# A change to a kernel

A Trainium2 kernel in raw Bass. Each change is traced through the code before it is run; then its result is given, and at the end why.

## The inputs

From the reference program:

~~~python
kernel_name = 'mk_cond_seq_d1_seqx_r2_3b6518'
_drawn_inputs = setup_inputs
def setup_inputs(seed: int=0):
    np.random.seed(seed)
    _w = jnp.asarray
    def _rec_inputs():
        import jax
        import jax.numpy as jnp
        _rk = jax.random.key(seed)
        x = -0.000125 + 0.9999 * jax.random.normal(jax.random.fold_in(_rk, 1), (4, 1024, 1024), jnp.float32)
        _lenS = 1024 - jax.random.randint(jax.random.fold_in(_rk, 7), (4,), 0, max(1, 1024 // 4) + 1, jnp.int32)
        _lenS2 = 1024 - jax.random.randint(jax.random.fold_in(_rk, 8), (4,), 0, max(1, 1024 // 4) + 1, jnp.int32)
        cond_2048 = 0.00782532 + 1.00527 * jax.random.normal(jax.random.fold_in(_rk, 11), (4, 1024), jnp.float32)
        return (x, cond_2048)
    x, cond_2048 = _rec_inputs()
    def _L0_cond_setup():
        import jax, jax.numpy as jnp
        import numpy as np
        B, T, LATENT, FFN, TEMB = (4, 2048, 128, 512, 1024)
        D = 8 * LATENT
        LN_EPS = 1e-05
        def _layernorm(h, g, b):
            mu = jnp.mean(h, axis=-1, keepdims=True)
            var = jnp.mean(jnp.square(h - mu), axis=-1, keepdims=True)
            return (h - mu) * jax.lax.rsqrt(var + LN_EPS) * g + b
        key = jax.random.key(seed)
        ks = jax.random.split(key, 12)
        s1 = 1.0 / np.sqrt(LATENT)
        s2 = 1.0 / np.sqrt(FFN)
        sd = 1.0 / np.sqrt(D)
        st = 1.0 / np.sqrt(TEMB)
        return {'x': jax.random.normal(ks[0], (B, T, D), dtype=jnp.float32), 'emb': jax.random.normal(ks[1], (B, TEMB), dtype=jnp.float32), 'W1': jax.random.uniform(ks[2], (8, LATENT, FFN), jnp.float32, -s1, s1), 'b1': jax.random.uniform(ks[3], (8, FFN), jnp.float32, -s1, s1), 'W2': jax.random.uniform(ks[4], (8, FFN, LATENT), jnp.float32, -s2, s2), 'b2': jax.random.uniform(ks[5], (8, LATENT), jnp.float32, -s2, s2), 'emb_W': jax.random.uniform(ks[6], (TEMB, 2 * D), jnp.float32, -st, st), 'emb_b': jax.random.uniform(ks[7], (2 * D,), jnp.float32, -st, st), 'ln_g': jnp.ones((D,), jnp.float32), 'ln_b': jnp.zeros((D,), jnp.float32), 'out_W': jax.random.uniform(ks[8], (D, D), jnp.float32, -sd, sd), 'out_b': jax.random.uniform(ks[9], (D,), jnp.float32, -sd, sd)}
    _L0_cond_all = _L0_cond_setup()
    _L0_cond_in = {k: v for k, v in _L0_cond_all.items() if k in ('W1', 'b1', 'W2', 'b2', 'emb_W', 'emb_b', 'ln_g', 'ln_b', 'out_W', 'out_b')}
    del _L0_cond_all
    return {'x': x, 'cond_2048': cond_2048, 'L0_cond_W1': _L0_cond_in['W1'], 'L0_cond_b1': _L0_cond_in['b1'], 'L0_cond_W2': _L0_cond_in['W2'], 'L0_cond_b2': _L0_cond_in['b2'], 'L0_cond_emb_W': _L0_cond_in['emb_W'], 'L0_cond_emb_b': _L0_cond_in['emb_b'], 'L0_cond_ln_g': _L0_cond_in['ln_g'], 'L0_cond_ln_b': _L0_cond_in['ln_b'], 'L0_cond_out_W': _L0_cond_in['out_W'], 'L0_cond_out_b': _L0_cond_in['out_b']}
def setup_inputs(seed=0):
    import zlib
    import numpy as np
    out = dict(_drawn_inputs(seed))
    spreads = {'L0_cond_ln_g': (1.0, 0.2), 'L0_cond_ln_b': (0.0, 0.1)}
    factors = {'L0_cond_emb_b': 6.371, 'L0_cond_out_b': 3.407}
    for name, (base, spread) in spreads.items():
        noise = np.random.default_rng([zlib.crc32(name.encode()), seed]).standard_normal(out[name].shape)
        drawn = base * np.exp(spread * noise) if base else spread * noise
        out[name] = jnp.asarray(drawn.astype(out[name].dtype))
    for name, factor in factors.items():
        out[name] = (out[name] * factor).astype(out[name].dtype)
    return out
~~~

## The kernel

This version passes the check below.

~~~python
from contextlib import ExitStack
import concourse.bass as bass
from concourse import mybir
P = 128
F32 = mybir.dt.float32
F32R = mybir.dt.float32r
ALU = mybir.AluOpType
ACT = mybir.ActivationFunctionType
BANK = 512
LN_EPS = 1e-5
def cond_ffn_program(nc, x, cond, W1, b1, W2, b2, emb_W, emb_b, ln_g, ln_b, out_W, out_b, out):
    B, T, D = x.shape
    G, L, FF = W1.shape
    C = FF // P
    KE = cond.shape[1] // P
    NE = emb_W.shape[1] // P
    TA = T
    SUB = TA // P
    NA = B * T // TA
    TB = BANK
    H = TA // TB
    NB = B * T // TB
    SB = TB // P
    K = G * C
    assert L == P and D == G * L and TA == 2 * BANK and D == 2 * BANK and G % 2 == 0 and C == 4
    y_scratch = nc.dram_tensor("y_scratch", [NB, P, G, TB], F32, kind="Internal").ap()
    R_B1 = 0
    R_B2 = R_B1 + G * C
    R_EB = R_B2 + G
    R_G = R_EB + NE
    R_B = R_G + G
    R_C = R_B + G
    ROWS = R_C + B * KE
    assert ROWS <= P
    with ExitStack() as ctx:
        def sb(name, shape, dt=F32, scope=ctx):
            return scope.enter_context(nc.sbuf_tensor(name, shape, dt))
        def sem(name):
            return ctx.enter_context(nc.semaphore(name))
        psum = ctx.enter_context(nc.psum_tensor("psum", [P, 8, BANK], F32))
        oW_hi = sb("oW_hi", [P, G, D], F32R)
        oW_lo = sb("oW_lo", [P, G, D], F32R)
        ident = sb("ident", [P, P])
        cols = sb("cols", [P, ROWS])
        ones_r = sb("ones_r", [P, P], F32R)
        eps = sb("eps", [P, 1])
        stat = sb("stat", [P, TB])
        sum_hi = sb("sum_hi", [P, TB], F32R)
        sum_lo = sb("sum_lo", [P, TB], F32R)
        cond_silu = sb("cond_silu", [P, KE, 32])
        emb_rows = sb("emb_rows", [P, BANK])
        vec_rows = emb_rows[:, 0:P]
        emb = sb("emb", [P, NE, B])
        mod_a = sb("mod_a", [P, B, G])
        mod_c = sb("mod_c", [P, B, G])
        mod_t = sb("mod_t", [P, B, G])
        with ExitStack() as a:
            W = sb("W", [P, G, 4, FF], F32R, a)
            xT_hi = sb("xT_hi", [P, 2, TA], F32R, a)
            xT_lo = sb("xT_lo", [P, 2, TA], F32R, a)
            g_raw = sb("g_raw", [P, 2, TA], F32, a)
            g_hi = sb("g_hi", [P, 2, TA], F32R, a)
            g_lo = sb("g_lo", [P, 2, TA], F32R, a)
            xT_raw = sb("xT_raw", [P, TA], F32, a)
            xin = sb("xin", [P, 2, SUB, P], F32, a)
            y_stage = sb("y_stage", [P, 2, TA], F32, a)
            wraw = sb("wraw", [P, 2, 2 * FF], F32, a)
            assert D == 2 * FF == KE * P
        with ExitStack() as b:
            yb0 = sb("yb0", [P, G, TB], F32, b)
            sq0 = sb("sq0", [P, G, TB], F32, b)
            s_hi0 = sb("s_hi0", [P, G, TB], F32R, b)
            sq = sb("sq", [P, G, TB], F32, b)
            yb1 = sb("yb1", [P, G, TB], F32, b)
            s_hi1 = sb("s_hi1", [P, G, TB], F32R, b)
            s_lo1 = sb("s_lo1", [P, G, TB], F32R, b)
            res = sb("res", [P, 2, D], F32, b)
            out_b_all = sb("out_b_all", [P, D], F32, b)
        with ExitStack() as b:
            sb("below_s_lo0", [P, G, TB], F32, b)
            s_lo0 = sb("s_lo0", [P, G, TB], F32R, b)
        yb = (yb0, yb1)
        s_hi = (s_hi0, s_hi1)
        s_lo = (s_lo0, s_lo1)
        W1_HI, W1_LO, W2_HI, W2_LO = range(4)
        HG = G // 2
        sp_waits = sem("sp_waits")
        ident_zeroed = sem("ident_zeroed")
        ident_ready = sem("ident_ready")
        vec_landed = sem("vec_landed")
        vec_turned = sem("vec_turned")
        cols_ready = sem("cols_ready")
        ones_set = sem("ones_set")
        ones_ready = sem("ones_ready")
        wraw_landed = [sem(f"wraw_landed{s}") for s in range(2)]
        w_hi_done = sem("w_hi_done")
        w_split0 = sem("w_split0")
        aw_hi_done = sem("aw_hi_done")
        pw_split = sem("pw_split")
        silu_cond_done = sem("silu_cond_done")
        cond_zeroed = sem("cond_zeroed")
        emb_landed = sem("emb_landed")
        emb_chunk = sem("emb_chunk")
        emb_copied = sem("emb_copied")
        emb_turned = sem("emb_turned")
        mod_step = sem("mod_step")
        x_landed = [sem(f"x_landed{s}") for s in range(2)]
        xT_psum = sem("xT_psum")
        xraw_done = sem("xraw_done")
        xhi_done = sem("xhi_done")
        xlo_done = sem("xlo_done")
        s1_done = sem("s1_done")
        gelu_done = sem("gelu_done")
        ghi_done = sem("ghi_done")
        glo_done = sem("glo_done")
        s2_done = sem("s2_done")
        y_psum_free = sem("y_psum_free")
        y_staged = sem("y_staged")
        y_stored = [sem(f"y_stored{s}") for s in range(2)]
        y0_landed = sem("y0_landed")
        y0_sum = sem("y0_sum")
        y0_split = sem("y0_split")
        y0_stat = sem("y0_stat")
        y0_mean = sem("y0_mean")
        y0_centred = sem("y0_centred")
        y0_squared = sem("y0_squared")
        y0_var = sem("y0_var")
        y0_std = sem("y0_std")
        y0_rstd = sem("y0_rstd")
        y0_normed = sem("y0_normed")
        y0_silu = sem("y0_silu")
        y0_shi = sem("y0_shi")
        y0_slo = sem("y0_slo")
        y_landed = [sem(f"y_landed{s}") for s in range(2)]
        tree = sem("tree")
        sum_split = sem("sum_split")
        stat_psum = sem("stat_psum")
        centred = sem("centred")
        squared = sem("squared")
        std_done = sem("std_done")
        rstd_done = sem("rstd_done")
        normed = sem("normed")
        silu_done = sem("silu_done")
        shi_done = sem("shi_done")
        slo_done = sem("slo_done")
        proj_done = sem("proj_done")
        out_b_landed = sem("out_b_landed")
        res_landed = [sem(f"res_landed{s}") for s in range(2)]
        res_biased = sem("res_biased")
        out_ready = sem("out_ready")
        out_stored = [sem(f"out_stored{s}") for s in range(2)]
        def ring(s):
            return psum[:, 2 * s:2 * s + 2, :].rearrange("p b n -> p (b n)")
        def y_psum(s):
            return psum[:, 4 + 2 * s:6 + 2 * s, :].rearrange("p b n -> p (b n)")
        proj = [ring(0), ring(1)]
        mean_ps = psum[:, 4]
        var_ps = psum[:, 5]
        K_EMB = list(range(2, K - 2, 3))[:KE]
        K_TURN = K_EMB[-1] + 2
        K_Y0, K_MEAN, K_VAR = 8, 15, 24
        assert len(K_EMB) == KE and NE == 4 * BANK // P
        def ring_plan(last):
            uses = [("S", 0), ("S", 1)]
            for k in range(K):
                if k % C == 0 and not (last and k // C + 1 == G):
                    uses.append(("T", k // C + 1))
                if last and k in K_EMB:
                    uses.append(("E", K_EMB.index(k)))
                if last and k == K_TURN:
                    uses.append(("F", 0))
                if last and k == K_MEAN:
                    uses.append(("M", 0))
                if last and k == K_VAR:
                    uses.append(("V", 0))
                if not (last and k + 2 >= K):
                    uses.append(("S", k + 2))
            slot = {u: (j + 1) % 2 for j, u in enumerate(uses)}
            before = {u: uses[j - 2] for j, u in enumerate(uses) if j >= 2}
            return slot, before
        PLAN = {last: ring_plan(last) for last in (False, True)}
        x_cols = x.rearrange("b (s p) (g l) -> b g p s l", p=P, l=L)
        y_out = y_scratch.rearrange("(i h) p g t -> i g p h t", h=H)
        oW_rows = out_W.rearrange("(g p) n -> g p n", p=P)
        ROWS_PER_BLOCK = G // (NA - 2)
        assert ROWS_PER_BLOCK == 4 and C == 4
        def load_weights(engine, m):
            s = m % 2
            engine.dma_start(wraw[:, s, 0:FF], W1[m]).then_inc(wraw_landed[s], 16)
            engine.dma_start(wraw[:, s, FF:2 * FF].rearrange("p (c l) -> p c l", c=C),
                             W2[m].rearrange("(c p) l -> p c l", p=P)).then_inc(wraw_landed[s], 16)
        x_rows = x.rearrange("b (h s p) d -> (b h) s p d", p=P, s=SB)
        out_rows = out.rearrange("b (h s p) d -> (b h) s p d", p=P, s=SB)
        block = ctx.enter_context(nc.Block())
        @block.sync
        def _(sp):
            def wait(signal, value):
                sp.wait_ge(signal, value)
                sp.sem_inc(sp_waits, 1)
            def load_x(i, g):
                sp.dma_start(xin[:, g % 2], x_cols[i, g]).then_inc(x_landed[g % 2], 16)
            load_x(0, 0)
            for r0, v in ((R_B1, b1.rearrange("g (c p) -> (g c) p", p=P)), (R_B2, b2),
                          (R_EB, emb_b.rearrange("(n p) -> n p", p=P)),
                          (R_G, ln_g.rearrange("(n p) -> n p", p=P)),
                          (R_B, ln_b.rearrange("(n p) -> n p", p=P)),
                          (R_C, cond.rearrange("b (k p) -> (b k) p", p=P))):
                sp.dma_start(vec_rows[r0:r0 + v.shape[0], :], v).then_inc(vec_landed, 16)
            load_x(0, 1)
            def load_emb(r):
                sp.dma_start(wraw[:].rearrange("p s q -> p (s q)"), emb_W[r * P:(r + 1) * P, :]
                             ).then_inc(emb_landed, 16)
            def body(i, start, last):
                if last:
                    wait(pw_split, 2 * (2 * G - 1))
                    load_emb(0)
                for k in range(K):
                    g = k // C
                    if start and k % C == 0 and g + 2 < G:
                        if g == 0:
                            wait(w_split0, 2)
                        else:
                            wait(pw_split, 2 * g)
                        load_weights(sp, g + 2)
                    if not start and not last and k % (2 * C) == 0:
                        r = ROWS_PER_BLOCK * i - ROWS_PER_BLOCK + g // 2
                        wait(pw_split, 2 * (G - 1) - 2 + 2 * r)
                        sp.dma_start(wraw[:, (g // 2) % 2], oW_rows[r]).then_inc(wraw_landed[(g // 2) % 2], 16)
                    if k % C == 0 and not (last and g + 2 >= G):
                        wait(xT_psum, G * i + g + 1)
                        if g + 2 < G:
                            load_x(i, g + 2)
                        else:
                            load_x(i + 1, g + 2 - G)
                    if last and k in K_EMB[:-1]:
                        r = K_EMB.index(k)
                        wait(emb_chunk, r + 1)
                        load_emb(r + 1)
                    if last and k == K_Y0:
                        wait(s2_done, K * i + 2 * C)
                        for s in range(2):
                            wait(y_stored[s], 16 * (G // 2 + 1))
                        sp.dma_start(yb[0][:], y_scratch[0]).then_inc(y0_landed, 16)
                    if last and k == K - 2:
                        wait(s1_done, K * NA)
                        sp.dma_start(yb[1][:], y_scratch[1]).then_inc(y_landed[1], 16)
                    if k % C == C - 1:
                        wait(y_staged, G * i + g + 1)
                        sp.dma_start(y_out[i, g], y_stage[:, g % 2].rearrange("p (h t) -> p h t", h=H)
                                     ).then_inc(y_stored[g % 2], 16)
            body(0, True, False)
            with sp.Fori(1, NA - 1) as i:
                body(i, False, False)
            body(NA - 1, False, True)
            for s in range(2):
                wait(y_stored[s], 16 * (NA * G // 2 + 1))
            def load_res(i, t):
                sp.dma_start(res[:, t % 2], x_rows[i, t]).then_inc(res_landed[t % 2], 16)
            sp.dma_start(out_b_all[:], out_b.rearrange("(o d) -> o d", o=1).to_broadcast([P, D])
                         ).then_inc(out_b_landed, 16)
            load_res(0, 0)
            load_res(0, 1)
            wait(y0_slo, HG)
            sp.dma_start(yb[0][:], y_scratch[2]).then_inc(y_landed[0], 16)
            def window(i, w, load, last):
                for t in range(SB):
                    wait(out_ready, SB * i + t + 1)
                    sp.dma_start(out_rows[i, t], res[:, t % 2]).then_inc(out_stored[t % 2], 16)
                    if not (last and t + 2 >= SB):
                        wait(out_stored[t % 2], 16 * ((SB // 2) * i + t // 2 + 1))
                        load_res(i + (t + 2) // SB, (t + 2) % SB)
                if load:
                    s = (w + 1) % 2
                    wait(slo_done, 2 * i + 2)
                    sp.dma_start(yb[s][:], y_scratch[i + 3]).then_inc(y_landed[s], 16)
            with sp.Fori(0, NB // 2 - 2) as j:
                window(2 * j, 0, True, False)
                window(2 * j + 1, 1, True, False)
            for i in range(NB - 4, NB):
                window(i, i % 2, i + 3 < NB, i == NB - 1)
            for s in range(2):
                wait(out_stored[s], 16 * NB * SB // 2)
        @block.gpsimd
        def _(pool):
            nc.gpsimd.memset(ident[:], 0.0).then_inc(ident_zeroed, 1)
            pool.wait_ge(ident_zeroed, 1)
            nc.gpsimd.affine_select(out=ident[:], in_=ident[:], compare_op=ALU.not_equal, fill=1.0,
                                    base=0, pattern=[[-1, P]], channel_multiplier=1).then_inc(ident_ready, 1)
            def low(hi, lo, raw):
                nc.gpsimd.tensor_tensor(lo, raw, hi.bitcast(F32), ALU.subtract).then_inc(pw_split, 1)
            for m in range(1, G):
                pool.wait_ge(wraw_landed[m % 2], 32 * (m // 2 + 1))
                for j in range(2):
                    pool.wait_ge(aw_hi_done, 2 * (m - 1) + j + 1)
                    low(W[:, m, 2 * j], W[:, m, 2 * j + 1], wraw[:, m % 2, j * FF:(j + 1) * FF])
            with pool.Fori(0, G // 2) as j:
                for s in range(2):
                    pool.wait_ge(aw_hi_done, 2 * (G - 1) + 2 * j + s + 1)
                    for c in (0, FF):
                        low(oW_hi[:, 2 * j + s, c:c + FF], oW_lo[:, 2 * j + s, c:c + FF], wraw[:, s, c:c + FF])
            def split_sum(n):
                nc.gpsimd.tensor_copy(sum_hi[:], stat[:]).then_inc(y0_split, 1)
                pool.wait_ge(y0_split, 2 * n + 1)
                nc.gpsimd.tensor_tensor(sum_lo[:], stat[:], sum_hi[:].bitcast(F32), ALU.subtract
                                        ).then_inc(y0_split, 1)
            pool.wait_ge(y0_landed, 16)
            for g in range(1, G):
                if g > 1:
                    pool.wait_ge(y0_sum, g - 1)
                nc.gpsimd.tensor_tensor(stat[:], yb0[:, 0] if g == 1 else stat[:], yb0[:, g], ALU.add
                                        ).then_inc(y0_sum, 1)
            pool.wait_ge(y0_sum, G - 1)
            split_sum(0)
            pool.wait_ge(y0_mean, 1)
            for g in range(G):
                nc.gpsimd.tensor_tensor(yb0[:, g], yb0[:, g], stat[:], ALU.subtract).then_inc(y0_centred, 1)
            pool.wait_ge(y0_centred, G)
            for g in range(1, G):
                pool.wait_ge(y0_squared, g // 2 + 1)
                if g > 1:
                    pool.wait_ge(y0_sum, G - 1 + g - 1)
                nc.gpsimd.tensor_tensor(stat[:], sq0[:, 0] if g == 1 else stat[:], sq0[:, g], ALU.add
                                        ).then_inc(y0_sum, 1)
            pool.wait_ge(y0_sum, 2 * (G - 1))
            pool.wait_ge(y0_stat, 1)
            split_sum(1)
            pool.wait_ge(y0_rstd, 3)
            for g in range(G):
                nc.gpsimd.tensor_tensor(yb0[:, g], yb0[:, g], stat[:], ALU.mult).then_inc(y0_normed, 1)
            pool.wait_ge(out_b_landed, 16)
            with pool.Fori(0, NB) as i:
                for t in range(SB):
                    pool.wait_ge(res_landed[t % 2], 16 * ((SB // 2) * i + t // 2 + 1))
                    nc.gpsimd.tensor_tensor(res[:, t % 2], res[:, t % 2], out_b_all[:], ALU.add
                                            ).then_inc(res_biased, 1)
        @block.scalar
        def _(act):
            load_weights(act, 0)
            load_weights(act, 1)
            act.sem_inc(y_psum_free, 2)
            for s in range(2):
                act.sem_inc(y_stored[s], 16)
            def copy_xT(n, slot):
                act.wait_ge(xT_psum, n + 1)
                nc.scalar.copy(xT_raw[:], ring(slot)).then_inc(xraw_done, 1)
            def round_xT(n, g):
                act.wait_ge(xraw_done, n + 1)
                nc.scalar.copy(xT_hi[:, g % 2], xT_raw[:]).then_inc(xhi_done, 1)
            def gelu(m, k, slot):
                act.wait_ge(s1_done, m + 1)
                nc.scalar.activation(g_raw[:, k % 2], ring(slot), ACT.Gelu,
                                     bias=cols[:, R_B1 + k:R_B1 + k + 1]).then_inc(gelu_done, 1)
            copy_xT(0, 0)
            round_xT(0, 0)
            act.wait_ge(cols_ready, 1)
            act.wait_ge(cond_zeroed, 1)
            nc.scalar.activation(cond_silu[:, :, 0:B], cols[:, R_C:R_C + B * KE].rearrange("p (b k) -> p k b", b=B),
                                 ACT.Silu).then_inc(silu_cond_done, 1)
            nc.scalar.preload_act_table(ACT.Gelu)
            gelu(0, 0, 1)
            gelu(1, 1, 0)
            def round_group(m):
                act.wait_ge(wraw_landed[m % 2], 32 * (m // 2 + 1))
                for j in range(2):
                    nc.scalar.copy(W[:, m, 2 * j], wraw[:, m % 2, j * FF:(j + 1) * FF]).then_inc(aw_hi_done, 1)
            round_group(1)
            def stage_y(i, g):
                act.wait_ge(s2_done, K * i + C * g + C)
                act.wait_ge(y_stored[g % 2], 16 * ((G // 2) * i + g // 2 + 1))
                nc.scalar.activation(y_stage[:, g % 2], y_psum(g % 2), ACT.Identity,
                                     bias=cols[:, R_B2 + g:R_B2 + g + 1]).then_inc(y_staged, 1)
                act.wait_ge(y_staged, G * i + g + 1)
                act.sem_inc(y_psum_free, 1)
            def body(i, start, last):
                slot, _ = PLAN[last]
                for k in range(K):
                    g = k // C
                    if ("T", g + 1) in slot and k % C == 0:
                        act.wait_ge(xlo_done, G * i + g + 1)
                        copy_xT(G * i + g + 1, slot["T", g + 1])
                        round_xT(G * i + g + 1, (g + 1) % G)
                    if ("S", k + 2) in slot:
                        act.wait_ge(glo_done, K * i + k + 1)
                        gelu(K * i + k + 2, (k + 2) % K, slot["S", k + 2])
                    if last and k == K_MEAN:
                        act.wait_ge(y0_stat, 1)
                        nc.scalar.copy(stat[:], ring(slot["M", 0])[:, 0:TB]).then_inc(y0_mean, 1)
                    if last and K_MEAN + 2 <= k < K_MEAN + 6:
                        j = k - K_MEAN - 2
                        act.wait_ge(y0_centred, 2 * j + 2)
                        if j == 0:
                            act.wait_ge(s2_done, K * i + 4 * C)
                        nc.scalar.activation(sq0[:, 2 * j:2 * j + 2], yb0[:, 2 * j:2 * j + 2], ACT.Square
                                             ).then_inc(y0_squared, 1)
                    if last and k == K_VAR:
                        act.wait_ge(y0_stat, 2)
                        act.wait_ge(y0_centred, G)
                        nc.scalar.copy(stat[:], ring(slot["V", 0])[:, 0:TB]).then_inc(y0_var, 1)
                        act.wait_ge(y0_var, 1)
                        nc.scalar.activation(stat[:], stat[:], ACT.Sqrt, bias=eps[:]).then_inc(y0_std, 1)
                        nc.scalar.preload_act_table(ACT.Gelu)
                    if start and k % C == 1 and g + 2 < G:
                        round_group(g + 2)
                    if not start and not last and k % (2 * C) == C - 1:
                        r = ROWS_PER_BLOCK * i - ROWS_PER_BLOCK + g // 2
                        act.wait_ge(wraw_landed[(g // 2) % 2],
                                    32 * G // 2 + 16 * (ROWS_PER_BLOCK // 2 * i - ROWS_PER_BLOCK // 2 + g // 4 + 1))
                        nc.scalar.copy(oW_hi[:, r], wraw[:, (g // 2) % 2]).then_inc(aw_hi_done, 1)
                    if k % C == C - 1 and not (last and g == G - 1):
                        stage_y(i, g)
            body(0, True, False)
            with act.Fori(1, NA - 1) as i:
                body(i, False, False)
            body(NA - 1, False, True)
            nc.scalar.preload_act_table(ACT.Silu)
            def silu_group(s, b, g):
                return nc.scalar.activation(yb[s][:, g], yb[s][:, g], ACT.Silu,
                                            scale=mod_a[:, b, g:g + 1], bias=mod_c[:, b, g:g + 1])
            act.wait_ge(mod_step, 5)
            for g in range(G):
                if g == HG:
                    stage_y(NA - 1, G - 1)
                act.wait_ge(y0_normed, g + 1)
                silu_group(0, 0, g).then_inc(y0_silu, 1)
            def norm(i, s, b):
                for h in range(2):
                    half = slice(h * HG, (h + 1) * HG)
                    act.wait_ge(centred, 2 * i + h + 1)
                    nc.scalar.activation(sq[:, half], yb[s][:, half], ACT.Square).then_inc(squared, 1)
                nc.scalar.preload_act_table(ACT.Sqrt)
                act.wait_ge(stat_psum, 2 * i + 2)
                nc.scalar.activation(stat[:], var_ps, ACT.Sqrt, bias=eps[:]).then_inc(std_done, 1)
                nc.scalar.preload_act_table(ACT.Silu)
                for g in range(G):
                    if g % HG == 0:
                        act.wait_ge(normed, 2 * i + g // HG + 1)
                    silu_group(s, b, g).then_inc(silu_done, 1)
            with act.Fori(0, NB // 2 - 1) as j:
                norm(2 * j, 1, j)
                norm(2 * j + 1, 0, j + 1)
            norm(NB - 2, 1, NB // 2 - 1)
        @block.vector
        def _(dve):
            nc.vector.memset(stat[:, 0:P], 1.0 / D).then_inc(ones_set, 1)
            nc.vector.memset(eps[:], LN_EPS).then_inc(ones_set, 1)
            nc.vector.memset(cond_silu[:], 0.0).then_inc(cond_zeroed, 1)
            dve.wait_ge(ones_set, 2)
            nc.vector.tensor_copy(ones_r[:], stat[:, 0:P]).then_inc(ones_ready, 1)
            dve.wait_ge(wraw_landed[0], 32)
            for j in range(2):
                raw = wraw[:, 0, j * FF:(j + 1) * FF]
                nc.vector.tensor_copy(W[:, 0, 2 * j], raw).then_inc(w_hi_done, 1)
                dve.wait_ge(w_hi_done, j + 1)
                nc.vector.tensor_tensor(W[:, 0, 2 * j + 1], raw, W[:, 0, 2 * j].bitcast(F32), ALU.subtract
                                        ).then_inc(w_split0, 1)
            dve.wait_ge(vec_turned, 1)
            nc.vector.tensor_copy(cols[:], psum[:, 4, 0:ROWS]).then_inc(cols_ready, 1)
            def rest_xT(n, g):
                dve.wait_ge(xhi_done, n + 1)
                nc.vector.tensor_tensor(xT_lo[:, g % 2], xT_raw[:], xT_hi[:, g % 2].bitcast(F32),
                                        ALU.subtract).then_inc(xlo_done, 1)
            def split_gelu(m, s):
                dve.wait_ge(gelu_done, m + 1)
                nc.vector.tensor_copy(g_hi[:, s], g_raw[:, s]).then_inc(ghi_done, 1)
                dve.wait_ge(ghi_done, m + 1)
                nc.vector.tensor_tensor(g_lo[:, s], g_raw[:, s], g_hi[:, s].bitcast(F32),
                                        ALU.subtract).then_inc(glo_done, 1)
            def modulation():
                dve.wait_ge(emb_copied, KE + 1)
                nc.vector.tensor_tensor(emb[:], emb[:], cols[:, R_EB:R_EB + NE].unsqueeze(2).to_broadcast([P, NE, B]),
                                        ALU.add).then_inc(mod_step, 1)
                dve.wait_ge(mod_step, 1)
                scale = emb[:, 0:G].rearrange("p g b -> p b g")
                shift = emb[:, G:NE].rearrange("p g b -> p b g")
                g_all = cols[:, R_G:R_G + G].unsqueeze(1).to_broadcast([P, B, G])
                b_all = cols[:, R_B:R_B + G].unsqueeze(1).to_broadcast([P, B, G])
                nc.vector.tensor_scalar(mod_t[:], scale, 1.0, None, ALU.add).then_inc(mod_step, 1)
                dve.wait_ge(mod_step, 2)
                nc.vector.tensor_tensor(mod_a[:], mod_t[:], g_all, ALU.mult).then_inc(mod_step, 1)
                nc.vector.tensor_tensor(mod_c[:], mod_t[:], b_all, ALU.mult).then_inc(mod_step, 1)
                dve.wait_ge(mod_step, 4)
                nc.vector.tensor_tensor(mod_c[:], mod_c[:], shift, ALU.add).then_inc(mod_step, 1)
            rest_xT(0, 0)
            split_gelu(0, 0)
            split_gelu(1, 1)
            def body(i, last):
                slot, _ = PLAN[last]
                for k in range(K):
                    g = k // C
                    if last and k in K_EMB:
                        r = K_EMB.index(k)
                        dve.wait_ge(emb_chunk, r + 1)
                        ps = ring(slot["E", r])[:, 0:BANK]
                        if r == 0:
                            nc.vector.tensor_copy(emb_rows[:], ps).then_inc(emb_copied, 1)
                        else:
                            dve.wait_ge(emb_copied, r)
                            nc.vector.tensor_tensor(emb_rows[:], ps, emb_rows[:], ALU.add).then_inc(emb_copied, 1)
                    if last and k == K_TURN:
                        dve.wait_ge(emb_turned, 1)
                        ps = ring(slot["F", 0])[:, 0:BANK].rearrange("p (c j m) -> p j c m", c=4, j=4)
                        nc.vector.tensor_copy(emb[:].rearrange("p (j c) b -> p j c b", j=4), ps[:, :, :, 0:B]
                                              ).then_inc(emb_copied, 1)
                    if ("T", g + 1) in slot and k % C == 0:
                        rest_xT(G * i + g + 1, (g + 1) % G)
                    if ("S", k + 2) in slot:
                        dve.wait_ge(s2_done, K * i + k + 1)
                        split_gelu(K * i + k + 2, k % 2)
                    if last and k in (K_VAR + 1, K_VAR + 2, K_VAR + 3):
                        dve.wait_ge(y0_std, 1)
                        cuts = (0, 160, 336, TB)
                        piece = slice(cuts[k - K_VAR - 1], cuts[k - K_VAR])
                        nc.vector.reciprocal(stat[:, piece], stat[:, piece]).then_inc(y0_rstd, 1)
                    if last and k == K_TURN + 2:
                        modulation()
            with dve.Fori(0, NA - 1) as i:
                body(i, False)
            body(NA - 1, True)
            for h in range(HG):
                two = slice(2 * h, 2 * h + 2)
                dve.wait_ge(y0_silu, 2 * h + 2)
                nc.vector.tensor_copy(s_hi0[:, two], yb0[:, two]).then_inc(y0_shi, 1)
                dve.wait_ge(y0_shi, h + 1)
                nc.vector.tensor_tensor(s_lo0[:, two], yb0[:, two], s_hi0[:, two].bitcast(F32),
                                        ALU.subtract).then_inc(y0_slo, 1)
            def group_sum(n, src):
                nc.vector.tensor_tensor(sq[:, 0:4], src[:, 0:4], src[:, 4:8], ALU.add).then_inc(tree, 1)
                dve.wait_ge(tree, 3 * n + 1)
                nc.vector.tensor_tensor(sq[:, 0:2], sq[:, 0:2], sq[:, 2:4], ALU.add).then_inc(tree, 1)
                dve.wait_ge(tree, 3 * n + 2)
                nc.vector.tensor_tensor(stat[:], sq[:, 0], sq[:, 1], ALU.add).then_inc(tree, 1)
                dve.wait_ge(tree, 3 * n + 3)
                nc.vector.tensor_copy(sum_hi[:], stat[:]).then_inc(sum_split, 1)
                dve.wait_ge(sum_split, 2 * n + 1)
                nc.vector.tensor_tensor(sum_lo[:], stat[:], sum_hi[:].bitcast(F32), ALU.subtract
                                        ).then_inc(sum_split, 1)
            def finish(i, t):
                dve.wait_ge(proj_done, SB * i + t + 1)
                dve.wait_ge(res_biased, SB * i + t + 1)
                nc.vector.tensor_tensor(res[:, t % 2], proj[t % 2], res[:, t % 2], ALU.add
                                        ).then_inc(out_ready, 1)
            def centre(i, s, h):
                half = yb[s][:, h * HG:(h + 1) * HG]
                nc.vector.tensor_tensor(half, half, mean_ps.unsqueeze(1).to_broadcast([P, HG, TB]),
                                        ALU.subtract).then_inc(centred, 1)
            def normalise(i, s, h):
                half = yb[s][:, h * HG:(h + 1) * HG]
                nc.vector.tensor_tensor(half, half, stat[:].unsqueeze(1).to_broadcast([P, HG, TB]),
                                        ALU.mult).then_inc(normed, 1)
            def split_silu(i, s, h):
                half = slice(h * HG, (h + 1) * HG)
                dve.wait_ge(silu_done, G * i + (h + 1) * HG)
                nc.vector.tensor_copy(s_hi[s][:, half], yb[s][:, half]).then_inc(shi_done, 1)
                dve.wait_ge(shi_done, 2 * i + h + 1)
                nc.vector.tensor_tensor(s_lo[s][:, half], yb[s][:, half], s_hi[s][:, half].bitcast(F32),
                                        ALU.subtract).then_inc(slo_done, 1)
            def window(i, s, landed, last):
                if last:
                    for t in range(SB):
                        finish(i, t)
                    return
                dve.wait_ge(y_landed[s], 16 * landed)
                group_sum(2 * i, yb[s])
                dve.wait_ge(stat_psum, 2 * i + 1)
                centre(i, s, 0)
                centre(i, s, 1)
                finish(i, 0)
                dve.wait_ge(squared, 2 * i + 2)
                group_sum(2 * i + 1, sq)
                dve.wait_ge(std_done, i + 1)
                nc.vector.reciprocal(stat[:], stat[:]).then_inc(rstd_done, 1)
                finish(i, 1)
                dve.wait_ge(rstd_done, i + 1)
                normalise(i, s, 0)
                normalise(i, s, 1)
                split_silu(i, s, 0)
                finish(i, 2)
                split_silu(i, s, 1)
                finish(i, 3)
            dve.wait_ge(s2_done, K * NA)
            with dve.Fori(0, NB // 2 - 1) as j:
                window(2 * j, 1, j + 1, False)
                window(2 * j + 1, 0, j + 1, False)
            window(NB - 2, 1, NB // 2, False)
            window(NB - 1, 0, 0, True)
        @block.tensor
        def _(pe):
            def turn_x(slot, g):
                for s in range(SUB):
                    mm = nc.tensor.transpose(ring(slot)[:, s * P:(s + 1) * P], xin[:, g % 2, s], ident[:])
                mm.then_inc(xT_psum, 1)
            def first(k, slot, part=None):
                g, c = k // C, k % C
                cut = slice(c * P, (c + 1) * P)
                for n, (w, v) in enumerate(((W1_HI, xT_hi), (W1_LO, xT_hi), (W1_HI, xT_lo))):
                    if n == 2 and part is not None:
                        pe.wait_ge(xlo_done, part)
                    for h in range(2):
                        mm = nc.tensor.matmul(ring(slot)[:, h * BANK:(h + 1) * BANK], W[:, g, w, cut],
                                              v[:, g % 2, h * BANK:(h + 1) * BANK],
                                              start=(n == 0), stop=(n == 2))
                mm.then_inc(s1_done, 1)
            def second(k):
                g, c = k // C, k % C
                cut = slice(c * P, (c + 1) * P)
                for n, (w, v) in enumerate(((W2_HI, g_hi), (W2_LO, g_hi), (W2_HI, g_lo))):
                    for h in range(2):
                        mm = nc.tensor.matmul(y_psum(g % 2)[:, h * BANK:(h + 1) * BANK], W[:, g, w, cut],
                                              v[:, k % 2, h * BANK:(h + 1) * BANK],
                                              start=(c == 0 and n == 0), stop=(c == C - 1 and n == 2))
                mm.then_inc(s2_done, 1)
            def mean_of_sum(ps):
                nc.tensor.matmul(ps, ones_r[:], sum_hi[:], start=True, stop=False)
                return nc.tensor.matmul(ps, ones_r[:], sum_lo[:], start=False, stop=True)
            def embed(r, ps):
                pe.wait_ge(emb_landed, 16 * (r + 1))
                for j in range(4):
                    mm = nc.tensor.matmul(ps[32 * j:32 * j + 32, 0:BANK], cond_silu[:, r],
                                          wraw[:].rearrange("p s q -> p (s q)")[:, j * BANK:(j + 1) * BANK],
                                          start=True, stop=True, tile_position=(0, 32 * j))
                mm.then_inc(emb_chunk, 1)
            pe.wait_ge(ident_ready, 1)
            pe.wait_ge(x_landed[0], 16)
            turn_x(0, 0)
            pe.wait_ge(vec_landed, 16 * 6)
            nc.tensor.transpose(psum[:, 4, 0:ROWS], vec_rows[0:ROWS, :], ident[0:ROWS, 0:ROWS]
                                ).then_inc(vec_turned, 1)
            pe.wait_ge(w_split0, 2)
            pe.wait_ge(xhi_done, 1)
            first(0, 1, part=1)
            first(1, 0)
            def body(i, start, last):
                slot, before = PLAN[last]
                def take(use):
                    kind, n = before[use]
                    if kind == "S":
                        pe.wait_ge(gelu_done, K * i + n + 1)
                    elif kind == "T":
                        pe.wait_ge(xraw_done, G * i + n + 1)
                    elif kind == "E":
                        pe.wait_ge(emb_copied, n + 1)
                    elif kind == "F":
                        pe.wait_ge(emb_copied, KE + 1)
                    else:
                        pe.wait_ge({"M": y0_mean, "V": y0_var}[kind], 1)
                    return slot[use]
                for k in range(K):
                    g = k // C
                    if k % C == 0 and ("T", g + 1) in slot:
                        if g + 1 < G:
                            pe.wait_ge(x_landed[(g + 1) % 2], 16 * ((G // 2) * i + (g + 1) // 2 + 1))
                        else:
                            pe.wait_ge(x_landed[0], 16 * ((G // 2) * i + G // 2 + 1))
                        turn_x(take(("T", g + 1)), (g + 1) % G)
                    if last and k in K_EMB:
                        r = K_EMB.index(k)
                        embed(r, ring(take(("E", r))))
                    if last and k == K_TURN:
                        ps = ring(take(("F", 0)))
                        pe.wait_ge(emb_copied, KE)
                        for c in range(4):
                            mm = nc.tensor.transpose(ps[:, c * P:(c + 1) * P], emb_rows[:, c * P:(c + 1) * P],
                                                     ident[:])
                        mm.then_inc(emb_turned, 1)
                    if last and k == K_MEAN:
                        s = take(("M", 0))
                        pe.wait_ge(y0_split, 2)
                        mean_of_sum(ring(s)[:, 0:TB]).then_inc(y0_stat, 1)
                    if last and k == K_VAR:
                        s = take(("V", 0))
                        pe.wait_ge(y0_split, 4)
                        mean_of_sum(ring(s)[:, 0:TB]).then_inc(y0_stat, 1)
                    if ("S", k + 2) in slot:
                        s = take(("S", k + 2))
                        if k % C == C - 2:
                            pe.wait_ge(xlo_done, G * i + g + 2)
                            if start and g + 1 < G:
                                pe.wait_ge(pw_split, 2 * (g + 1))
                        first((k + 2) % K, s)
                    pe.wait_ge(glo_done, K * i + k + 1)
                    if k % C == 0:
                        pe.wait_ge(y_psum_free, G * i + g + 1)
                    second(k)
            pe.wait_ge(silu_cond_done, 1)
            pe.wait_ge(ones_ready, 1)
            body(0, True, False)
            with pe.Fori(1, NA - 1) as i:
                body(i, False, False)
            body(NA - 1, False, True)
            def project(s, t, g):
                cut = slice(t * P, (t + 1) * P)
                for n, (v, w) in enumerate(((s_hi[s], oW_hi), (s_hi[s], oW_lo), (s_lo[s], oW_hi))):
                    for h in range(2):
                        mm = nc.tensor.matmul(proj[t % 2][:, h * BANK:(h + 1) * BANK], v[:, g, cut],
                                              w[:, g, h * BANK:(h + 1) * BANK],
                                              start=(g == 0 and n == 0), stop=(g == G - 1 and n == 2))
                if g == G - 1:
                    mm.then_inc(proj_done, 1)
            def window(i, s, first, last):
                at_mean, at_var = ((1, 1), (2, 4)) if first else ((1, 0), (2, 2))
                for t in range(SB):
                    if not (first and t < 2):
                        pe.wait_ge(out_ready, SB * i + t - 1)
                    for g in range(G):
                        if t == 0 and first and g % 2 == 0:
                            pe.wait_ge(y0_slo, g // 2 + 1)
                        if t == 0 and not first and g % HG == 0:
                            pe.wait_ge(slo_done, 2 * i - 2 + g // HG + 1)
                        project(s, t, g)
                        if (t, g) == at_mean and not last:
                            if first:
                                pe.wait_ge(y_psum_free, NA * G + 2)
                            pe.wait_ge(sum_split, 4 * i + 2)
                            mean_of_sum(mean_ps).then_inc(stat_psum, 1)
                        if (t, g) == at_var and not last:
                            pe.wait_ge(sum_split, 4 * i + 4)
                            mean_of_sum(var_ps).then_inc(stat_psum, 1)
            window(0, 0, True, False)
            window(1, 1, False, False)
            with pe.Fori(1, NB // 2 - 1) as j:
                window(2 * j, 0, False, False)
                window(2 * j + 1, 1, False, False)
            window(NB - 2, 0, False, False)
            window(NB - 1, 1, False, True)
_INS = ["x", "cond_2048", "L0_cond_W1", "L0_cond_b1", "L0_cond_W2", "L0_cond_b2", "L0_cond_emb_W",
        "L0_cond_emb_b", "L0_cond_ln_g", "L0_cond_ln_b", "L0_cond_out_W", "L0_cond_out_b"]
def kernel(**inputs):
    import numpy as _np
    import concourse.bacc as _bacc
    from concourse import mybir as _mybir
    from concourse.bass_utils import run_bass_kernel_spmd as _run
    nc = _bacc.Bacc("TRN2", target_bir_lowering=False, num_devices=1)
    arrays, args = {}, []
    for name in _INS:
        a = _np.ascontiguousarray(inputs[name])
        arrays[f"in_{name}"] = a
        args.append(nc.dram_tensor(f"in_{name}", a.shape, _mybir.dt.from_np(a.dtype), kind="ExternalInput").ap())
    args.append(nc.dram_tensor("out", arrays["in_x"].shape, F32, kind="ExternalOutput").ap())
    cond_ffn_program(nc, *args)
    r = _run(nc, [arrays], core_ids=[0])
    return r.results[0]["out"]
~~~

## The check

Each version is built for the chip and then run in the instruction-level simulator with its race detector on. The run must end, and the outputs must be finite and agree with the reference within bounds. A version can fail by a data race, a semaphore race, a deadlock, NaN or inf, wrong values, a read of memory that it has not written, or a refusal by the build. The simulator fills memory that was never written with NaN and refuses most reads of bytes that still belong to an earlier tile.

## Change 1, to the kernel above

~~~diff
--- before.py
+++ after.py
@@ -156,7 +156,7 @@
         proj = [ring(0), ring(1)]
         mean_ps = psum[:, 4]
         var_ps = psum[:, 5]
-        K_EMB = list(range(2, K - 2, 3))[:KE]
+        K_EMB = list(range(7, K - 2, 3))[:KE]
         K_TURN = K_EMB[-1] + 2
         K_Y0, K_MEAN, K_VAR = 8, 15, 24
         assert len(K_EMB) == KE and NE == 4 * BANK // P
~~~

### Trace

1. The single hunk changes the start of `K_EMB` from 2 to 7. That moves the "E" uses of the ring PSUM slots, the `load_emb` points into `wraw`, the `emb_chunk`/`emb_copied` steps, and `K_TURN = K_EMB[-1] + 2`. `K_TURN` in turn places the "F" use and the call of `modulation()`.

2. Numbers: B=4, T=1024, D=1024, G=8, C=4, K=32, KE=8, NE=16, NA=4, NB=8. The old list was 2,5,...,23 with `K_TURN` 25. The new range(7, 30, 3) gives 7,10,13,16,19,22,25,28, which is eight entries. `len(K_EMB) == KE` holds and 16 == 4*512/128 holds, so the assertion does not stop the build. `K_TURN` becomes 30.

3. Does the ring plan still agree across engines? Both the plan and the PE body order the uses T, E, F, M, V, S within a trip. At k=7, E0 is followed by S9. At k=15 come M and S17, and at k=16 T5, E3, S18: T5 takes M's slot behind `y0_mean`, and E3 takes S17's slot behind `gelu_done`. At k=24 come T7, V, S26. V follows S25 in its slot, S26 follows T7, and E6 at k=25 follows V behind `y0_var`. The tail is E7, S30 (k=28), S31 (k=29), F (k=30). F reuses S30's slot after `gelu_done` reaches K*3+31. These overwrites are ordered.

4. Can the later embedding stall the loop? SP waits `emb_chunk` r+1 at the same k where PE runs `embed(r)`. The last load, of chunk 7, is issued at k=25 after seven chunks, and PE consumes it at k=28. DVE takes chunk r at that k before its later GELU split. At k=25 PE's E6 needs `y0_var` from ACT at k=24. ACT needs `y0_stat` 2, issued by PE at k=24. No cycle appears there.

5. Does a later `wraw` read meet the early load of `yb[1]` at k=30? Phase-a offsets: W 0-64 KiB, xT_hi and xT_lo 64-80, the three GELU buffers 80-104, xT_raw 104-108, xin 108-116, y_stage 116-124, wraw 124-132. Phase b puts yb1 at 64-80 and out_b_all at 120-124. Neither reaches `wraw`. E7 also precedes `first` for S31 on PE, and the Trainium skill's TensorE page says matmuls complete in program order, so `s1_done` 128 covers it as well.

6. Does the transpose still find its data? PE at k=30 waits `emb_copied` 8, reached after DVE's add at k=28, then raises `emb_turned`. DVE at k=30 waits for it, writes `emb`, and raises `emb_copied` to 9. Both sites lie inside `range(K)`, so this part runs.

7. Is `modulation()` still traced? Its only call is `if last and k == K_TURN + 2: modulation()` inside `for k in range(K)`. `K_TURN + 2` is 32, while k ends at 31. Before the change it was 27, inside the loop. The condition is now never true, so none of the five instructions with `.then_inc(mod_step, 1)` is emitted.

8. Who else raises `mod_step`? The increments inside `modulation` are the only ones: emb add, `mod_t`, `mod_a`, and two for `mod_c`. The semaphore therefore remains 0. After its last body ACT executes `act.wait_ge(mod_step, 5)` ahead of every `silu_group`, so this wait cannot be met.

9. Is unwritten `mod_a` or `mod_c` read first? Their only reads are in `silu_group`, behind that wait on the in-order ACT stream. No NaN comes from them.

10. What follows the block? ACT gives no `y0_silu`, so DVE stops at `dve.wait_ge(y0_silu, 2)`. Then `y0_slo` stays 0, PE stops in window 0 at `pe.wait_ge(y0_slo, 1)`, and SP stops either on `y0_slo` 4 or earlier: ACT's `stage_y(NA - 1, G - 1)` also lies behind the wait, so `y_staged` never reaches 32, and SP's k=31 wait holds it. The Pool statistics can finish, since DVE still runs the reciprocals at k=25, 26 and 27. Pool then waits for `out_b_landed`, whose DMA SP never issues.

11. Weighing: the ring, `wraw` and overlay checks show no earlier race, and the unread modulation buffers stay unread. The missing `mod_step` increments are certain on every schedule. The forecast is that the main loop completes nearly all its work, and then every engine waits for ever behind ACT's `mod_step` wait.

Verdict before the run: it deadlocks (chance of passing: 2 in 100).

### Result

The version deadlocked.

~~~text
DeadlockException: Deadlock detected!
simulate(): machine quiescent with 48 timeline(s) still parked — deadlock:
  core 0 I-1586: parked on SemWait { wait: SyncWait { sync_type: semaphore, id: 120, ant_name: Some("mod_step"), wait_mode: sem_ge_imm, wait_value: Some(5), wait_reg: None }, receive_overhead_ns: 4 }
  core 0 I-2307: parked on SemWait { wait: SyncWait { sync_type: semaphore, id: 147, ant_name: Some("y0_silu"), wait_mode: sem_ge_imm, wait_value: Some(2), wait_reg: None }, receive_overhead_ns: 7 }
  core 0 I-395: parked on SemWait { wait: SyncWait { sync_type: semaphore, id: 133, ant_name: Some("y_staged"), wait_mode: sem_ge_imm, wait_value: Some(32), wait_reg: None }, receive_overhead_ns: 0 }
[cut]
~~~

## Trying a fix

Trace steps 7 and 8 found this: `K_TURN + 2` is 32, outside `range(K)`. I-1586 is ACT's `mod_step` wait for 5; I-2307 is DVE's `y0_silu` wait for 2; I-395 is SP's `y_staged` wait for 32. `modulation()` must run at k = 31.

~~~diff
--- before.py
+++ after.py
@@ -512,5 +512,5 @@
                         piece = slice(cuts[k - K_VAR - 1], cuts[k - K_VAR])
                         nc.vector.reciprocal(stat[:, piece], stat[:, piece]).then_inc(y0_rstd, 1)
-                    if last and k == K_TURN + 2:
+                    if last and k == K_TURN + 1:
                         modulation()
             with dve.Fori(0, NA - 1) as i:
~~~

At k = 31 DVE emits all five `mod_step` increments. Their first wait, `emb_copied` 9, counts a copy that DVE issued at k = 30, so no cycle arises. The F slot is read before `y0_slo` lets PE project into it, through `mod_step` and `y0_silu`. All eight embedding chunks keep their places. The remaining risk is a hidden race between the later E uses and the ring, but each use waits for the reader two uses back. Chance of passing: 93 in 100.

The patched version passed the check.

The run confirms that the patch cures the fault: all five increments are emitted again and the check passes, with no race found at the later E and F uses; it was not run on a chip. The later embedding schedule stays whole. The patch gives up one step of k between the turn at k = 30 and the modulation, now at k = 31. That index is not the only one that would serve: any place in the DVE stream after the copy at k = 30 and before its first wait on `y0_silu` emits the increments too. The assert on `len(K_EMB)` still does not bound `K_TURN + 1` below K and could be mended.

## Why change 1 failed

The deciding rule comes from the code: a `wait_ge` passes only if enough increments exist, and a block under a Python condition that is never true emits none. Before the change the modulation fell at k = 27, inside the loop. The assert on `len(K_EMB)` never guarded `K_TURN + 2 < K`. A chip would hang too, since the missing increments are absent from the program; the Trainium skill's page on debugging hangs lists unsatisfiable semaphore waits as a cause.

The trace in hindsight. The forecast was right. Steps 7 and 8 decided it, and both hold. Step 10 left SP's stop as `y0_slo` 4 "or earlier" and resolved it within the step; the message confirms the earlier one. Its stops for PE and Pool follow from the code, though the shown part of the message does not list them. The pass of the patched version agrees with steps 3 to 6, which found no earlier fault in the ring, the loads or the turn.

To carry over. When a schedule list in an unrolled Python loop is shifted, check that every index derived from it, such as `K_TURN + 2`, still falls inside the loop's range. A block keyed to an index outside it is silently not emitted, and its increments go with it.
